# A change to a kernel

A Trainium2 kernel in raw Bass. Each change is traced through the code before it is run; then its result is given, and at the end why.

## The inputs

From the reference program:

~~~python
kernel_name = 'mk_vit_tower_postln_d2_tok_img1024_r4_f86a9c'
~~~

The reference program's inputs, by name, type and shape:

~~~text
x: float32 [32, 3, 96, 96]
L0_tok_W: float32 [256, 768]
L0_tok_b: float32 [256]
L0_tok_cls_token: float32 [1, 1, 256]
L0_tok_pos_embedding: float32 [1, 37, 256]
L0_attn_q_heads: float32 [256, 256]
L0_attn_k_heads: float32 [256, 256]
L0_attn_v_heads: float32 [256, 256]
L0_attn_output_proj: float32 [256, 256]
L0_ffn_Wr: float32 [8, 256]
L0_ffn_We: float32 [8, 256, 256]
L1_attn_w_q: float32 [16, 64, 256]
L1_attn_w_k: float32 [16, 64, 256]
L1_attn_w_v: float32 [16, 64, 256]
L1_attn_w_o: float32 [1024, 256]
L1_ffn_w_gate: float32 [1024, 256]
L1_ffn_w_up: float32 [1024, 256]
L1_ffn_w_down: float32 [256, 1024]
~~~

## The kernel

This version passes the check below. Parts that the changes do not touch are left out, as marked.

~~~python
from contextlib import ExitStack
import numpy as np
import concourse.bass as bass
from concourse import mybir
F32 = mybir.dt.float32
BF16 = mybir.dt.bfloat16
U32 = mybir.dt.uint32
ALU = mybir.AluOpType
ACT = mybir.ActivationFunctionType
AX = mybir.AxisListType
B, SIDE, PATCH, CH = 32, 96, 16, 3
PER_SIDE = SIDE // PATCH
S = PER_SIDE * PER_SIDE + 1
D = 256
PD = CH * PATCH * PATCH
IMG = 3
GT = IMG * S
NG = -(-B // IMG)
KP = PD // 128
KD = D // 128
H = 16
QUADS = 4
D0 = D // H
D1 = 64
W1 = H * D1
KO = W1 // 128
E = 8
CAP = int(S * 2 / E * 1.5) + 1
FF = 1024
KF = FF // 128
EPS = 1e-5
MASKED = -1e30
ROUND = 1.5 * 2.0 ** 23
def fillings(kind, numbers, ahead=0):
    return [(kind, u, ahead) for u in numbers]
A_SLOTS = (fillings("s0", (2, 3)) + fillings("p0", range(QUADS)) + fillings("o0", (0,)) + fillings("t0", (0,))
           + fillings("y0", (0,)) + fillings("h1t", (0,)) + fillings("logit", (0,)) + fillings("tok", (0,), 1)
           + fillings("moe", (0,)) + fillings("place", (0,)) + fillings("moe", (1, 2, 3)) + fillings("qk0", (0,), 1)
           + fillings("v0", (0,), 1) + fillings("s0", (0, 1), 1))
B_SLOTS = (fillings("qk1", range(4)) + fillings("v1", range(2)) + fillings("s1", range(QUADS))
           + fillings("p1", range(QUADS)) + fillings("o1", (0, 1)) + fillings("t1", (0,))
           + fillings("o1", (2, 3)) + fillings("y1", (0,)) + fillings("t1", (1,)) + fillings("xqt", (0,)) + fillings("gu", range(4)) + fillings("hqt", range(2))
           + fillings("h2t", (0,), 1) + fillings("down", (0,)))
A_BANKS, B_BANKS = 3, 5
assert len(A_SLOTS) % A_BANKS == 0 and len(B_SLOTS) % B_BANKS == 0
KINDS = list(dict.fromkeys(k for k, _, _ in A_SLOTS + B_SLOTS))
FILLS = {k: [x for x, _, _ in A_SLOTS + B_SLOTS].count(k) for k in KINDS}
def vit_tower(nc, xp, consts, pos, cls, tokb, tokw, qk0w, v0w, o0w, wr, we, qk1w, v1w, o1w, wg, wu, wd, out):
    ctx = ExitStack()
    with ctx:
        def sb(name, shape, dt=F32):
            return ctx.enter_context(nc.sbuf_tensor(name, shape, dt))
        def sem(name):
            return ctx.enter_context(nc.semaphore(name))
        cst = sb("cst", [128, 128 + 2 * GT + 2 + E])
        ident = cst[:, 0:128]
        mask_f = cst[0:GT, 128:128 + GT]
        before_f = cst[0:GT, 128 + GT:128 + 2 * GT]
        parity = cst[:, 128 + 2 * GT:130 + 2 * GT]
        iota = cst[0:GT, 130 + 2 * GT:130 + 2 * GT + E]
        ident_b = sb("ident_b", [128, 128], BF16)
        mask_b = sb("mask_b", [GT, 4, GT], BF16)
        before_b = sb("before_b", [GT, GT], BF16)
        ones = sb("ones", [128, 128])
        eps_t = sb("eps_t", [128, 1])
        mhalf = sb("mhalf", [128, 1])
        magic_t = sb("magic_t", [128, 1])
        pos_t = sb("pos_t", [128, KD, S])
        cls_t = sb("cls_t", [128, KD])
        tokb_t = sb("tokb_t", [128, KD])
        tokw_t = sb("tokw_t", [128, KP, D])
        qk0w_t = sb("qk0w_t", [128, KD, 2 * D])
        v0w_t = sb("v0w_t", [128, KD, D])
        o0w_t = sb("o0w_t", [128, KD, D])
        wr_t = sb("wr_t", [128, KD, E])
        we_t = sb("we_t", [128, KD, E * D])
        qk1w_t = sb("qk1w_t", [128, KD, 2 * W1])
        v1w_t = sb("v1w_t", [128, KD, W1])
        o1w_t = sb("o1w_t", [128, KO, D])
        wff = sb("wff", [128, 3, 2048])
        wq = sb("wq", [128, 3, 2048], BF16)
# ... lines 82 to 100 left out
        h1 = sb("h1", [GT, D])
        h1t = sb("h1t", [128, KD, GT])
        logit = sb("logit", [GT, E])
        top = sb("top", [GT, 8])
        top_at = sb("top_at", [GT, 8], U32)
# ... lines 106 to 122 left out
        nmax1 = sb("nmax1", [GT, H])
        p1 = sb("p1", [GT, H, GT])
        p1t = sb("p1t", [GT, H, GT])
        rsum1 = sb("rsum1", [GT, H])
        o1 = sb("o1", [GT, W1])
        o1t = sb("o1t", [128, KO, GT])
        z1 = sb("z1", [GT, D])
# ... lines 130 to 156 left out
        banks = [ctx.enter_context(nc.psum_tensor(f"bank{i}", [128, 512], F32)) for i in range(8)]
        full = {k: sem("full_" + k) for k in KINDS}
        drained = {k: sem("drained_" + k) for k in KINDS if k not in ("s0", "s1", "y0", "gu")}
        w_in = {k: sem("in_" + k) for k in
                ["const", "tok", "l0", "moe", "qk1", "v1", "o1", "ff"]}
        x_ready = sem("x_ready")
        out_done = sem("out_done")
        posb_sum = sem("posb_sum")
# ... lines 165 to 190 left out
        hidr0_ready, hidr_ready, hq_ready = sem("hidr0_ready"), sem("hidr_ready"), sem("hq_ready")
        def bank_of(stage, kind, u=0):
            slots, n, base = (A_SLOTS, A_BANKS, 0) if stage == "A" else (B_SLOTS, B_BANKS, A_BANKS)
            return banks[base + [x[:2] for x in slots].index((kind, u)) % n]
        def drained_when(kind, u, g):
            if kind in ("s0", "s1"):
                return shifted[int(kind[1])], QUADS * g + u + 1
            if kind == "y0":
                return h1_ready, g + 1
            if kind == "moe":
                return drained["moe"], E * g + 2 * u + 2
            if kind == "gu":
                return (relu_ready, hid_ready)[u % 2], 2 * g + u // 2 + 1
            return drained[kind], FILLS[kind] * g + u + 1
        def claim(pe, stage, kind, u, g):
            slots, n = (A_SLOTS, A_BANKS) if stage == "A" else (B_SLOTS, B_BANKS)
            at = [x[:2] for x in slots].index((kind, u))
            turn = g - slots[at][2]
            while True:
                at -= n
                if at < 0:
                    at, turn = at + len(slots), turn - 1
                k, v, ahead = slots[at]
                if not isinstance(g, int):
                    pe.wait_ge(*drained_when(k, v, turn + ahead))
                elif turn + ahead >= NG:
                    continue
                elif turn + ahead >= 0:
                    pe.wait_ge(*drained_when(k, v, turn + ahead))
                return bank_of(stage, kind, u)
        def later(g):
            return not (isinstance(g, int) and g == 0)
        block = ctx.enter_context(nc.Block())
        @block.sync
        def _(sp):
            sp.dma_start(cst[:, :], consts).then_inc(w_in["const"], 16)
            sp.dma_start(pos_t[:, :, :], pos).then_inc(w_in["const"], 16)
            sp.dma_start(cls_t[:, :], cls).then_inc(w_in["const"], 16)
            sp.dma_start(tokb_t[:, :], tokb).then_inc(w_in["const"], 16)
            sp.dma_start(tokw_t[:, :, :], tokw).then_inc(w_in["tok"], 16)
            sp.dma_start(x_in[:, :, :], xp[0]).then_inc(x_ready, 16)
            sp.dma_start(qk0w_t[:, :, :], qk0w).then_inc(w_in["l0"], 16)
            sp.dma_start(v0w_t[:, :, :], v0w).then_inc(w_in["l0"], 16)
            sp.dma_start(o0w_t[:, :, :], o0w).then_inc(w_in["l0"], 16)
            sp.dma_start(wr_t[:, :, :], wr).then_inc(w_in["moe"], 16)
            sp.dma_start(we_t[:, :, :], we).then_inc(w_in["moe"], 16)
            sp.wait_ge(full["tok"], 1)
            sp.dma_start(x_in[:, :, :], xp[1]).then_inc(x_ready, 16)
            sp.dma_start(wff[:, 0, :], wg).then_inc(w_in["ff"], 16)
            sp.dma_start(wff[:, 1, :], wu).then_inc(w_in["ff"], 16)
            sp.dma_start(wff[:, 2, :], wd).then_inc(w_in["ff"], 16)
            sp.dma_start(qk1w_t[:, :, :], qk1w).then_inc(w_in["qk1"], 16)
            sp.dma_start(v1w_t[:, :, :], v1w).then_inc(w_in["v1"], 16)
            sp.dma_start(o1w_t[:, :, :], o1w).then_inc(w_in["o1"], 16)
            def store(g):
                sp.wait_ge(out_ready, g + 1)
                sp.dma_start(out[g], res[:, :]).then_inc(out_done, 16)
            with sp.Fori(1, NG - 1) as g:
                sp.wait_ge(full["tok"], g + 1)
                sp.dma_start(x_in[:, :, :], xp[g + 1]).then_inc(x_ready, 16)
                store(g - 1)
            store(NG - 2)
            store(NG - 1)
            sp.wait_ge(out_done, 16 * NG)
        @block.tensor
        def _(pe):
            def mm(o, l, r, first=True, last=True):
                return nc.tensor.matmul(o, l, r, start=first, stop=last)
            def embed(g):
                ps = claim(pe, "A", "tok", 0, g)
                pe.wait_ge(x_ready, 16 * g + 16)
                for m in range(KD):
                    for k in range(KP):
                        last = mm(ps[:, m * GT:(m + 1) * GT], tokw_t[:, k, m * 128:(m + 1) * 128], x_in[:, k, :],
                                  k == 0, k == KP - 1)
                last.then_inc(full["tok"], 1)
            def project0(g):
                ps = claim(pe, "A", "qk0", 0, g)
                pe.wait_ge(drained["tok"], g + 1)
                for m in range(4):
                    for k in range(KD):
                        last = mm(ps[:, m * GT:(m + 1) * GT], qk0w_t[:, k, m * 128:(m + 1) * 128], h0t[:, k, :],
                                  k == 0, k == KD - 1)
                last.then_inc(full["qk0"], 1)
                ps = claim(pe, "A", "v0", 0, g)
                for k in range(KD):
                    last = mm(ps[0:GT, 0:D], h0t[:, k, :], v0w_t[:, k, :], k == 0, k == KD - 1)
                last.then_inc(full["v0"], 1)
            def mask(ps):
                mm(ps[0:GT, 0:4 * GT], ident_b[0:GT, 0:GT], mask_b[:, :, :], True, False)
            def scores0(g, j):
                ps = claim(pe, "A", "s0", j, g)
                if j == 0:
                    pe.wait_ge(drained["qk0"], g + 1)
                mask(ps)
                for i in range(4):
                    r = slice(32 * j, 32 * j + 32)
                    last = mm(ps[0:GT, i * GT:(i + 1) * GT], q0[r, i % 2, i // 2, :], k0[r, i // 2, :], False, i == 3)
                last.then_inc(full["s0"], 1)
            def flip_probs(g, layer, j):
                ps = claim(pe, "AB"[layer], f"p{layer}", j, g)
                pe.wait_ge(probs[layer], QUADS * g + j + 1)
                src = (p0, p1)[layer]
                for i in range(4):
                    last = nc.tensor.transpose(ps[0:GT, i * GT:(i + 1) * GT], src[:, 4 * j + i, :], ident[0:GT, 0:GT])
                last.then_inc(full[f"p{layer}"], 1)
            def mix0(g, j):
                if j == 0:
                    claim(pe, "A", "o0", 0, g)
                    pe.wait_ge(drained["v0"], g + 1)
                ps = bank_of("A", "o0")
                pe.wait_ge(drained["p0"], QUADS * g + j + 1)
                for h in range(4 * j, 4 * j + 4):
                    last = mm(ps[0:GT, h * (D0 + 1):(h + 1) * (D0 + 1)], p0t[:, h, :], v0[:, h, :])
                if j == QUADS - 1:
                    last.then_inc(full["o0"], 1)
            def out0_flip(g):
                ps = claim(pe, "A", "t0", 0, g)
                pe.wait_ge(drained["o0"], g + 1)
                for k in range(KD):
                    last = nc.tensor.transpose(ps[:, k * GT:(k + 1) * GT], o0[:, k * 128:(k + 1) * 128], ident[0:GT, 0:GT])
                last.then_inc(full["t0"], 1)
            def out0(g):
                ps = claim(pe, "A", "y0", 0, g)
                pe.wait_ge(drained["t0"], g + 1)
                for k in range(KD):
                    mm(ps[0:GT, 0:D], o0t[:, k, :], o0w_t[:, k, :], k == 0, False)
                for k in range(KD):
                    last = mm(ps[0:GT, k * 128:(k + 1) * 128], h0t[:, k, :], ident, False, k == KD - 1)
                last.then_inc(full["y0"], 1)
            def h1_flip(g):
                ps = claim(pe, "A", "h1t", 0, g)
                pe.wait_ge(h1_ready, g + 1)
                for k in range(KD):
                    last = nc.tensor.transpose(ps[:, k * GT:(k + 1) * GT], h1[:, k * 128:(k + 1) * 128], ident[0:GT, 0:GT])
                last.then_inc(full["h1t"], 1)
            def route(g):
                ps = claim(pe, "A", "logit", 0, g)
                pe.wait_ge(drained["h1t"], g + 1)
                for k in range(KD):
                    last = mm(ps[0:GT, 0:E], h1t[:, k, :], wr_t[:, k, :], k == 0, k == KD - 1)
                last.then_inc(full["logit"], 1)
            def experts(g, u):
                ps = claim(pe, "A", "moe", u, g)
                for k in range(KD):
                    last = mm(ps[0:GT, :], h1t[:, k, :], we_t[:, k, u * 512:(u + 1) * 512], k == 0, k == KD - 1)
                last.then_inc(full["moe"], 1)
            def places(g):
                ps = claim(pe, "A", "place", 0, g)
                pe.wait_ge(chosen_ready, g + 1)
                mm(ps[0:GT, 0:E], before_b[:, :], chosen[:, :]).then_inc(full["place"], 1)
            def h2_flip(g):
                ps = claim(pe, "B", "h2t", 0, g)
                pe.wait_ge(h2_ready, g + 1)
                for k in range(KD):
                    last = nc.tensor.transpose(ps[:, k * GT:(k + 1) * GT], h2[:, k * 128:(k + 1) * 128], ident[0:GT, 0:GT])
                last.then_inc(full["h2t"], 1)
            def project1(g, u):
                ps = claim(pe, "B", "qk1", u, g)
                if u == 0:
                    pe.wait_ge(drained["h2t"], g + 1)
                for m in range(4):
                    for k in range(KD):
                        c = (4 * u + m) * 128
                        last = mm(ps[:, m * GT:(m + 1) * GT], qk1w_t[:, k, c:c + 128], h2t[:, k, :], k == 0, k == KD - 1)
                last.then_inc(full["qk1"], 1)
            def values1(g, u):
                ps = claim(pe, "B", "v1", u, g)
                for k in range(KD):
                    last = mm(ps[0:GT, :], h2t[:, k, :], v1w_t[:, k, u * 512:(u + 1) * 512], k == 0, k == KD - 1)
                last.then_inc(full["v1"], 1)
            def scores1(g, j):
                ps = claim(pe, "B", "s1", j, g)
                pe.wait_ge(drained["qk1"], 4 * g + 2 * (j // 2) + 2)
                mask(ps)
                r = slice(64 * (j % 2), 64 * (j % 2) + 64)
                for i in range(4):
                    t = 4 * (j // 2) + i
                    last = mm(ps[0:GT, i * GT:(i + 1) * GT], q1[r, t, :], k1[r, t, :], False, i == 3)
                last.then_inc(full["s1"], 1)
            def mix1(g, j):
                ps = claim(pe, "B", "o1", j, g)
                if j == 0:
                    pe.wait_ge(drained["v1"], 2 * g + 2)
                pe.wait_ge(drained["p1"], QUADS * g + j + 1)
                for i in range(4):
                    h = 4 * j + i
                    last = mm(ps[0:GT, i * (D1 + 1):(i + 1) * (D1 + 1)], p1t[:, h, :], v1[:, h, :])
                last.then_inc(full["o1"], 1)
            def out1_flip(g, u):
                ps = claim(pe, "B", "t1", u, g)
                pe.wait_ge(drained["o1"], QUADS * g + 2 * u + 2)
                for i in range(4):
                    c = (4 * u + i) * 128
                    last = nc.tensor.transpose(ps[:, i * GT:(i + 1) * GT], o1[:, c:c + 128], ident[0:GT, 0:GT])
                last.then_inc(full["t1"], 1)
            def out1(g, half):
                ps = claim(pe, "B", "y1", 0, g) if half == 0 else bank_of("B", "y1")
                pe.wait_ge(drained["t1"], 2 * g + half + 1)
                for k in range(4 * half, 4 * half + 4):
                    last = mm(ps[0:GT, 0:D], o1t[:, k, :], o1w_t[:, k, :], k == 0, k == KO - 1)
                if half:
                    last.then_inc(full["y1"], 1)
            def xq_flip(g):
                ps = claim(pe, "B", "xqt", 0, g)[:, :].bitcast(BF16)
                pe.wait_ge(xq_ready, g + 1)
                for k in range(KD):
                    last = nc.tensor.transpose(ps[:, k * 112:k * 112 + GT], xq[:, k * 128:(k + 1) * 128], ident_b[0:GT, 0:GT])
                last.then_inc(full["xqt"], 1)
            def gate_up(g, u):
                ps = claim(pe, "B", "gu", u, g)
                if u == 0:
                    pe.wait_ge(drained["xqt"], g + 1)
                    pe.wait_ge(wq_ready, 3)
                w = (gate_q, up_q)[u % 2]
                for k in range(KD):
                    last = mm(ps[0:GT, :], xqt[:, k, :], w[:, k, (u // 2) * 512:(u // 2) * 512 + 512], k == 0, k == KD - 1)
                last.then_inc(full["gu"], 1)
            def hq_flip(g, u):
                ps = claim(pe, "B", "hqt", u, g)[:, :].bitcast(BF16)
                pe.wait_ge(hq_ready, 2 * g + u + 1)
                for i in range(4):
                    c = (4 * u + i) * 128
                    last = nc.tensor.transpose(ps[:, i * 112:i * 112 + GT], hq[:, c:c + 128], ident_b[0:GT, 0:GT])
                last.then_inc(full["hqt"], 1)
            def down(g):
                ps = claim(pe, "B", "down", 0, g)
                pe.wait_ge(drained["hqt"], 2 * g + 2)
                for k in range(KF):
                    last = mm(ps[0:GT, 0:D], hqt[:, k, :], down_q[:, k, :], k == 0, k == KF - 1)
                last.then_inc(full["down"], 1)
            def sum_sizes():
                pe.wait_ge(wabs_ready, 3)
                mm(bank_of("B", "xqt")[:, 0:3], ones[:, :], wabs[:, :]).then_inc(wsum_full, 1)
            def stage_a(g):
                embed(g)
                pe.wait_ge(w_in["l0"], 48)
                project0(g)
                pe.wait_ge(tables_ready, 6)
                for j in range(QUADS):
                    scores0(g, j)
                for j in range(QUADS):
                    flip_probs(g, 0, j)
                for j in range(QUADS):
                    mix0(g, j)
                out0_flip(g)
                out0(g)
                sum_sizes()
                h1_flip(g)
                pe.wait_ge(w_in["moe"], 32)
                route(g)
                embed(g + 1)
                experts(g, 0)
                places(g)
                experts(g, 1)
                experts(g, 2)
                experts(g, 3)
                project0(g + 1)
                scores0(g + 1, 0)
                scores0(g + 1, 1)
                h2_flip(g)
            def stage_b(g):
                for u in range(4):
                    project1(g, u)
                for u in range(2):
                    values1(g, u)
                for j in range(QUADS):
                    scores1(g, j)
                for j in range(QUADS):
                    flip_probs(g, 1, j)
                mix1(g, 0)
                mix1(g, 1)
                out1_flip(g, 0)
                mix1(g, 2)
                mix1(g, 3)
                out1(g, 0)
                out1_flip(g, 1)
                out1(g, 1)
                xq_flip(g)
                for u in range(4):
                    gate_up(g, u)
                for u in range(2):
                    hq_flip(g, u)
                down(g)
            def both(a, b, more=True):
                project1(b, 0)
                project1(b, 1)
                scores0(a, 2)
                project1(b, 2)
                scores0(a, 3)
                project1(b, 3)
                flip_probs(a, 0, 0)
                values1(b, 0)
                flip_probs(a, 0, 1)
                values1(b, 1)
                for j in range(QUADS):
                    scores1(b, j)
                    if j < 2:
                        flip_probs(a, 0, 2 + j)
                    mix0(a, j)
                for j in range(3):
                    flip_probs(b, 1, j)
                out0_flip(a)
                flip_probs(b, 1, 3)
                mix1(b, 0)
                mix1(b, 1)
                out0(a)
                out1_flip(b, 0)
                mix1(b, 2)
                mix1(b, 3)
                out1(b, 0)
                out1_flip(b, 1)
                h1_flip(a)
                out1(b, 1)
                route(a)
                if more:
                    embed(a + 1)
                experts(a, 0)
                places(a)
                experts(a, 1)
                xq_flip(b)
                experts(a, 2)
                experts(a, 3)
                for u in range(4):
                    gate_up(b, u)
                if more:
                    project0(a + 1)
                    scores0(a + 1, 0)
                    scores0(a + 1, 1)
                hq_flip(b, 0)
                hq_flip(b, 1)
                h2_flip(a)
                down(b)
            pe.wait_ge(w_in["const"], 64)
            pe.wait_ge(w_in["tok"], 16)
            stage_a(0)
            pe.wait_ge(wmean_ready, 1)
            pe.wait_ge(w_in["qk1"], 16)
            pe.wait_ge(w_in["v1"], 16)
            pe.wait_ge(w_in["o1"], 16)
            both(1, 0)
            with pe.Fori(2, NG - 1) as g:
                both(g, g - 1)
            both(NG - 1, NG - 2, more=False)
            stage_b(NG - 1)
        @block.scalar
        def _(act):
            def copy(o, i, scale=1.0):
                return nc.scalar.activation(o, i, ACT.Copy, scale=scale)
            def rows(ps, n):
                return ps[:, 0:n * GT].rearrange("p (k t) -> p k t", k=n)
            def keep_qk0(g):
                act.wait_ge(full["qk0"], g + 1)
                ps = rows(bank_of("A", "qk0"), 4)
                for par in range(2):
                    nc.scalar.activation(q0[:, par, :, :], ps[:, 0:2, :], ACT.Copy, scale=parity[:, par:par + 1])
                copy(k0[:, :, :], ps[:, 2:4, :]).then_inc(drained["qk0"], 1)
                act.wait_ge(full["v0"], g + 1)
                ps = bank_of("A", "v0")
                copy(v0[:, :, 0:D0], ps[0:GT, 0:D].rearrange("p (h d) -> p h d", h=H)).then_inc(drained["v0"], 1)
            def exponentials(g, layer, j):
                act.wait_ge(shifted[layer], QUADS * g + j + 1)
                p = (p0, p1)[layer][:, 4 * j:4 * j + 4, :]
                nc.scalar.activation(p, p, ACT.Exp).then_inc(probs[layer], 1)
            def keep_flipped(g, layer, j):
                act.wait_ge(full[f"p{layer}"], QUADS * g + j + 1)
                ps = bank_of("AB"[layer], f"p{layer}", j)
                copy((p0t, p1t)[layer][:, 4 * j:4 * j + 4, :], rows(ps, 4)[0:GT]).then_inc(drained[f"p{layer}"], 1)
            def keep_rows(g, stage, kind, dst, n, u=0, per=1):
                act.wait_ge(full[kind], per * g + u + 1)
                copy(dst, rows(bank_of(stage, kind, u), n)).then_inc(drained[kind], 1)
            def keep_qk1(g, u):
                act.wait_ge(full["qk1"], 4 * g + u + 1)
                ps = rows(bank_of("B", "qk1", u), 4)
                dst = (q1, k1)[u % 2][:, 4 * (u // 2):4 * (u // 2) + 4, :]
                copy(dst, ps, D1 ** -0.5 if u % 2 == 0 else 1.0).then_inc(drained["qk1"], 1)
            def keep_v1(g, u):
                act.wait_ge(full["v1"], 2 * g + u + 1)
                ps = bank_of("B", "v1", u)
                copy(v1[:, 8 * u:8 * u + 8, 0:D1], ps[0:GT, :].rearrange("p (h d) -> p h d", h=8)).then_inc(drained["v1"], 1)
            def gap_exp(g):
                act.wait_ge(gap_ready, g + 1)
                nc.scalar.activation(egap[:, :], gap[:, :], ACT.Exp).then_inc(egap_ready, 1)
            def round_x(g):
                act.wait_ge(xscale_ready, g + 1)
                nc.scalar.activation(xr[:, :], h3[:, :], ACT.Identity, scale=xscale[:, :], bias=magic_t[0:GT, :]).then_inc(xr_ready, 1)
            def keep_xqt(g):
                act.wait_ge(full["xqt"], g + 1)
                ps = bank_of("B", "xqt")[:, :].bitcast(BF16)[:, 0:KD * 112].rearrange("p (k t) -> p k t", k=KD)
                copy(xqt[:, :, :], ps[:, :, 0:GT]).then_inc(drained["xqt"], 1)
            def relu_gate(g, half):
                act.wait_ge(full["gu"], 4 * g + 2 * half + 1)
                if later(g):
                    act.wait_ge(hid_ready, 2 * g)
                nc.scalar.activation(relu[:, half, :], bank_of("B", "gu", 2 * half)[0:GT, :], ACT.Relu).then_inc(relu_ready, 1)
                act.wait_ge(relu_ready, 2 * g + half + 1)
                nc.scalar.activation(relu[:, half, :], relu[:, half, :], ACT.Square).then_inc(relu2_ready, 1)
            def round_h1(g):
                act.wait_ge(hscale_ready, g + 1)
                nc.scalar.activation(hidr[:, 512:1024], hid[:, 1, :], ACT.Identity, scale=hscale[:, :],
                                     bias=magic_t[0:GT, :]).then_inc(hidr_ready, 1)
            def keep_hqt(g, u):
                act.wait_ge(full["hqt"], 2 * g + u + 1)
                ps = bank_of("B", "hqt", u)[:, :].bitcast(BF16)[:, 0:4 * 112].rearrange("p (k t) -> p k t", k=4)
                copy(hqt[:, 4 * u:4 * u + 4, :], ps[:, :, 0:GT]).then_inc(drained["hqt"], 1)
            def ternary_round(i):
                if i == 0:
                    act.wait_ge(winv_ready, 1)
                nc.scalar.activation(wff[:, i, :], wff[:, i, :], ACT.Identity, scale=winv[:, i:i + 1], bias=magic_t[:, :]).then_inc(wround, 1)
            def stage_a(g):
# ... lines 601 to 603 left out
                for j in range(QUADS):
                    keep_flipped(g, 0, j)
                keep_rows(g, "A", "t0", o0t[:, :, :], KD)
                keep_rows(g, "A", "h1t", h1t[:, :, :], KD)
                ternary_round(0)
                gap_exp(g)
                ternary_round(1)
                ternary_round(2)
                keep_qk0(g + 1)
                exponentials(g + 1, 0, 0)
                keep_rows(g, "B", "h2t", h2t[:, :, :], KD)
                exponentials(g + 1, 0, 1)
            def stage_b(g):
                for u in range(4):
                    keep_qk1(g, u)
                for u in range(2):
                    keep_v1(g, u)
                for j in range(QUADS):
                    exponentials(g, 1, j)
                for j in range(QUADS):
                    keep_flipped(g, 1, j)
                for u in range(2):
                    keep_rows(g, "B", "t1", o1t[:, 4 * u:4 * u + 4, :], 4, u, 2)
                round_x(g)
                keep_xqt(g)
                relu_gate(g, 0)
                relu_gate(g, 1)
                round_h1(g)
                keep_hqt(g, 0)
                keep_hqt(g, 1)
            def both(a, b, more=True):
                keep_qk1(b, 0)
                keep_qk1(b, 1)
                exponentials(a, 0, 2)
                keep_qk1(b, 2)
                exponentials(a, 0, 3)
                keep_qk1(b, 3)
                keep_flipped(a, 0, 0)
                keep_v1(b, 0)
                keep_flipped(a, 0, 1)
                keep_v1(b, 1)
                for j in range(QUADS):
                    if j < 2:
                        keep_flipped(a, 0, 2 + j)
                    exponentials(b, 1, j)
                for j in range(3):
                    keep_flipped(b, 1, j)
                keep_rows(a, "A", "t0", o0t[:, :, :], KD)
                keep_flipped(b, 1, 3)
                keep_rows(b, "B", "t1", o1t[:, 0:4, :], 4, 0, 2)
                keep_rows(b, "B", "t1", o1t[:, 4:8, :], 4, 1, 2)
                keep_rows(a, "A", "h1t", h1t[:, :, :], KD)
                gap_exp(a)
                round_x(b)
                keep_xqt(b)
                relu_gate(b, 0)
                relu_gate(b, 1)
                if more:
                    keep_qk0(a + 1)
                round_h1(b)
                keep_hqt(b, 0)
                keep_hqt(b, 1)
                keep_rows(a, "B", "h2t", h2t[:, :, :], KD)
                if more:
                    exponentials(a + 1, 0, 0)
                    exponentials(a + 1, 0, 1)
            act.wait_ge(w_in["const"], 64)
            act.wait_ge(tables_ready, 6)
            stage_a(0)
            both(1, 0)
            with act.Fori(2, NG - 1) as g:
                both(g, g - 1)
            both(NG - 1, NG - 2, more=False)
            stage_b(NG - 1)
        @block.vector
        def _(dve):
            def keep_h0t(g):
                dve.wait_ge(full["tok"], g + 1)
                ps = bank_of("A", "tok")[:, 0:KD * GT].rearrange("p (k i s) -> p k i s", k=KD, i=IMG)
                for k in range(KD):
                    last = nc.vector.tensor_tensor(h0t[:, k, :].rearrange("p (i s) -> p i s", i=IMG), ps[:, k],
                                                   pos_t[:, k:k + 1, :].to_broadcast([128, IMG, S]), ALU.add)
                last.then_inc(drained["tok"], 1)
            def shift(g, layer, j):
                dve.wait_ge(full[f"s{layer}"], QUADS * g + j + 1)
                ps = bank_of("AB"[layer], f"s{layer}", j)[0:GT, 0:4 * GT].rearrange("p (h t) -> p h t", h=4)
                nm = (nmax0, nmax1)[layer][:, 4 * j:4 * j + 4]
                nc.vector.tensor_reduce(nm, ps, AX.X, ALU.max, negate=True).then_inc(nmax_ready[layer], 1)
                dve.wait_ge(nmax_ready[layer], QUADS * g + j + 1)
                nc.vector.tensor_tensor(
                    (p0, p1)[layer][:, 4 * j:4 * j + 4, :], ps, nm.unsqueeze(2).to_broadcast([GT, 4, GT]), ALU.add
                ).then_inc(shifted[layer], 1)
                dve.wait_ge(shifted[layer], QUADS * g + j + 1)
            def normalise(g, layer, j, heads, width, dst):
                kind = f"o{layer}"
                per = FILLS[kind]
                dve.wait_ge(full[kind], per * g + j + 1)
                ps = bank_of("AB"[layer], kind, j)[0:GT, 0:heads * (width + 1)].rearrange("p (h d) -> p h d", h=heads)
                rs = (rsum0, rsum1)[layer][:, heads * j:heads * (j + 1)]
                nc.vector.reciprocal(rs, ps[:, :, width]).then_inc(rsum_ready[layer], 1)
                dve.wait_ge(rsum_ready[layer], per * g + j + 1)
                nc.vector.tensor_tensor(dst.rearrange("p (h d) -> p h d", h=heads), ps[:, :, 0:width],
                                        rs.unsqueeze(2).to_broadcast([GT, heads, width]), ALU.mult).then_inc(drained[kind], 1)
            def variance(g, i, src):
                nc.vector.bn_stats(stats[:, i, :], src).then_inc(ln_stats[i], 1)
                dve.wait_ge(ln_stats[i], g + 1)
                dve.nop(nofuse=True)
                nc.vector.bn_aggr(mv[:, i, :], stats[:, i, :]).then_inc(ln_var[i], 1)
            def standardise(g, i, dst, src):
                dve.wait_ge(ln_var[i], g + 1)
                dve.wait_ge(ln_rstd[i], g + 1)
                return nc.vector.tensor_scalar(dst, src, mv[:, i, 0:1], rstd[:, i:i + 1], ALU.subtract, ALU.mult)
            def norm0_front(g):
                dve.wait_ge(full["y0"], g + 1)
                variance(g, 0, bank_of("A", "y0")[0:GT, 0:D])
            def norm0_back(g):
                standardise(g, 0, h1[:, :], bank_of("A", "y0")[0:GT, 0:D]).then_inc(h1_ready, 1)
            def choose(g):
                dve.wait_ge(full["logit"], g + 1)
                dve.nop(nofuse=True)
                lg = bank_of("A", "logit")[0:GT, 0:E]
                nc.vector.max(top[:, :], lg).then_inc(top_ready, 1)
                dve.wait_ge(top_ready, g + 1)
                dve.nop(nofuse=True)
                nc.vector.max_index(top_at[:, :], top[:, :], lg).then_inc(drained["logit"], 1)
                nc.vector.tensor_tensor(gap[:, :], top[:, 1:2], top[:, 0:1], ALU.subtract).then_inc(gap_ready, 1)
                dve.wait_ge(drained["logit"], g + 1)
                nc.vector.tensor_copy(top_atf[:, :], top_at[:, 0:2]).then_inc(atf_ready, 1)
                dve.wait_ge(atf_ready, g + 1)
# ... lines 733 to 736 left out
            def gate_sum(g):
                dve.wait_ge(egap_ready, g + 1)
                nc.vector.tensor_scalar(esum[:, :], egap[:, :], 1.0, None, ALU.add).then_inc(esum_ready, 1)
                nc.vector.scalar_tensor_tensor(gate1[:, :], second[:, :], egap[:, :], first[:, :], ALU.mult, ALU.add).then_inc(gate1_ready, 1)
            def gate_share(g):
                dve.wait_ge(esum_ready, g + 1)
                nc.vector.reciprocal(share[:, :], esum[:, :]).then_inc(share_ready, 1)
            def gate_softmax(g):
                dve.wait_ge(share_ready, g + 1)
                dve.wait_ge(gate1_ready, g + 1)
                nc.vector.tensor_scalar(gate2[:, :], gate1[:, :], share[:, :], None, ALU.mult).then_inc(gate2_ready, 1)
            def gate_keep(g):
                dve.wait_ge(full["place"], g + 1)
                dve.wait_ge(gate2_ready, g + 1)
                nc.vector.scalar_tensor_tensor(gates[:, :], bank_of("A", "place")[0:GT, 0:E], float(CAP), gate2[:, :],
                                               ALU.is_lt, ALU.mult).then_inc(drained["place"], 1)
            def add_experts(g, u):
                dve.wait_ge(full["moe"], 4 * g + u + 1)
                if u == 0:
                    dve.wait_ge(drained["place"], g + 1)
                ps = bank_of("A", "moe", u)
                for i in range(2):
                    e = 2 * u + i
                    if e > 0:
                        dve.wait_ge(drained["moe"], E * g + e)
                    nc.vector.scalar_tensor_tensor(acc[:, :], ps[0:GT, i * D:(i + 1) * D], gates[:, e:e + 1],
                                                   (h1 if e == 0 else acc)[:, :], ALU.mult, ALU.add).then_inc(drained["moe"], 1)
            def norm1_front(g):
                dve.wait_ge(drained["moe"], E * g + E)
                variance(g, 1, acc[:, :])
            def norm1_back(g):
                standardise(g, 1, h2[:, :], acc[:, :]).then_inc(h2_ready, 1)
            def norm2_front(g):
                dve.wait_ge(full["y1"], g + 1)
                nc.vector.tensor_tensor(z1[:, :], bank_of("B", "y1")[0:GT, 0:D], h2[:, :], ALU.add).then_inc(drained["y1"], 1)
                dve.wait_ge(drained["y1"], g + 1)
                variance(g, 2, z1[:, :])
            def norm2_back(g):
                standardise(g, 2, h3[:, :], z1[:, :]).then_inc(h3_ready, 1)
            def x_max(g):
                dve.wait_ge(h3_ready, g + 1)
                nc.vector.tensor_reduce(xmax[:, :], h3[:, :], AX.X, ALU.max, apply_absolute_value=True).then_inc(xmax_ready, 1)
            def x_step(g):
                dve.wait_ge(xmax_ready, g + 1)
                nc.vector.tensor_scalar(xstep[:, :], xmax[:, :], EPS, 1.0 / 127.0, ALU.max, ALU.mult).then_inc(xstep_ready, 1)
            def x_scale(g):
                dve.wait_ge(xstep_ready, g + 1)
                nc.vector.reciprocal(xscale[:, :], xstep[:, :]).then_inc(xscale_ready, 1)
            def x_quantised(g):
                dve.wait_ge(xr_ready, g + 1)
                nc.vector.tensor_scalar(xq[:, :], xr[:, :], ROUND, 127.0, ALU.subtract, ALU.min).then_inc(xq_ready, 1)
            def h_step(g):
                nc.vector.tensor_tensor(xstep2[:, :], xstep[:, :], xstep[:, :], ALU.mult).then_inc(xstep2_ready, 1)
                dve.wait_ge(xstep2_ready, g + 1)
                nc.vector.scalar_tensor_tensor(hstep[:, :], xstep2[:, :], xstep[:, :], gu_size[0:GT, :], ALU.mult, ALU.mult).then_inc(hstep_ready, 1)
            def h_least(g):
                dve.wait_ge(hstep_ready, g + 1)
                nc.vector.tensor_scalar(hstep127[:, :], hstep[:, :], 127.0 / EPS, None, ALU.mult).then_inc(hstep127_ready, 1)
                dve.wait_ge(hstep127_ready, g + 1)
                nc.vector.reciprocal(hleast[:, :], hstep127[:, :]).then_inc(hleast_ready, 1)
            def hidden(g, half):
                dve.wait_ge(full["gu"], 4 * g + 2 * half + 2)
                dve.wait_ge(relu2_ready, 2 * g + half + 1)
                nc.vector.tensor_tensor(hid[:, half, :], relu[:, half, :], bank_of("B", "gu", 2 * half + 1)[0:GT, :], ALU.mult).then_inc(hid_ready, 1)
                dve.wait_ge(hid_ready, 2 * g + half + 1)
                nc.vector.tensor_reduce(hmax[:, half:half + 1], hid[:, half, :], AX.X, ALU.max, apply_absolute_value=True).then_inc(hmax_ready, 1)
            def h_size0(g):
                dve.wait_ge(hmax_ready, 2 * g + 1)
                dve.wait_ge(hleast_ready, g + 1)
                nc.vector.tensor_scalar(hmax0[:, :], hmax[:, 0:1], 1.0 / 127.0, hleast[:, :], ALU.mult, ALU.max).then_inc(hmax0_ready, 1)
            def h_scale(g):
                dve.wait_ge(hmax_ready, 2 * g + 2)
                dve.wait_ge(hmax0_ready, g + 1)
                nc.vector.tensor_scalar(hsize[:, :], hmax[:, 1:2], 1.0 / 127.0, hmax0[:, :], ALU.mult, ALU.max).then_inc(hsize_ready, 1)
                dve.wait_ge(hsize_ready, g + 1)
                nc.vector.reciprocal(hscale[:, :], hsize[:, :]).then_inc(hscale_ready, 1)
            def round_h0(g):
                dve.wait_ge(hscale_ready, g + 1)
                nc.vector.tensor_scalar(hidr[:, 0:512], hid[:, 0, :], hscale[:, :], ROUND, ALU.mult, ALU.add).then_inc(hidr0_ready, 1)
            def y_step(g):
                nc.vector.scalar_tensor_tensor(ystep[:, :], hsize[:, :], hstep[:, :], wmean[0:GT, 2:3], ALU.mult, ALU.mult).then_inc(ystep_ready, 1)
            def quantise_h(g, half):
                c = slice(half * 512, half * 512 + 512)
                dve.wait_ge((hidr0_ready, hidr_ready)[half], g + 1)
                nc.vector.tensor_scalar(hq[:, c], hidr[:, c], ROUND, 127.0, ALU.subtract, ALU.min).then_inc(hq_ready, 1)
            def norm3(g):
                dve.wait_ge(full["down"], g + 1)
                dve.wait_ge(ystep_ready, g + 1)
                nc.vector.scalar_tensor_tensor(z2[:, :], bank_of("B", "down")[0:GT, 0:D], ystep[:, :], h3[:, :],
                                               ALU.mult, ALU.add).then_inc(drained["down"], 1)
                dve.wait_ge(drained["down"], g + 1)
                variance(g, 3, z2[:, :])
                if later(g):
                    dve.wait_ge(out_done, 16 * g)
                standardise(g, 3, res[:, :], z2[:, :]).then_inc(out_ready, 1)
            def stage_a(g):
                keep_h0t(g)
                for j in range(QUADS):
                    shift(g, 0, j)
                ternary_sums()
                normalise(g, 0, 0, H, D0, o0[:, :])
                norm0_front(g)
                ternary_sizes()
                norm0_back(g)
                choose(g)
                gate_sum(g)
                gate_share(g)
                gate_softmax(g)
                ternary_clip(0)
                gate_keep(g)
                keep_h0t(g + 1)
                ternary_clip(1)
                for u in range(4):
                    add_experts(g, u)
                norm1_front(g)
                norm1_back(g)
                shift(g + 1, 0, 0)
                shift(g + 1, 0, 1)
                ternary_clip(2)
                dve.wait_ge(gu_size_ready, 1)
            def stage_b(g):
                for j in range(QUADS):
                    shift(g, 1, j)
                for j in range(QUADS):
                    normalise(g, 1, j, 4, D1, o1[:, 256 * j:256 * j + 256])
                norm2_front(g)
                norm2_back(g)
                x_max(g)
                x_step(g)
                x_scale(g)
                x_quantised(g)
                h_step(g)
                h_least(g)
                hidden(g, 0)
                h_size0(g)
                hidden(g, 1)
                h_scale(g)
                round_h0(g)
                y_step(g)
                quantise_h(g, 0)
                quantise_h(g, 1)
                norm3(g)
            def both(a, b, more=True):
                for j in range(2, QUADS):
                    shift(a, 0, j)
                for j in range(QUADS):
                    shift(b, 1, j)
                normalise(a, 0, 0, H, D0, o0[:, :])
                for j in range(2):
                    normalise(b, 1, j, 4, D1, o1[:, 256 * j:256 * j + 256])
                norm0_front(a)
                for j in range(2, 4):
                    normalise(b, 1, j, 4, D1, o1[:, 256 * j:256 * j + 256])
                norm0_back(a)
                norm2_front(b)
# ... lines 892 to 898 left out
                x_scale(b)
                if more:
                    keep_h0t(a + 1)
                h_step(b)
                x_quantised(b)
# ... lines 904 to 918 left out
                quantise_h(b, 1)
                if more:
                    shift(a + 1, 0, 0)
                    shift(a + 1, 0, 1)
                norm3(b)
            def ternary_sums():
                dve.wait_ge(w_in["ff"], 48)
                for i in range(3):
                    nc.vector.tensor_reduce(wabs[:, i:i + 1], wff[:, i, :], AX.X, ALU.add, apply_absolute_value=True).then_inc(wabs_ready, 1)
            def ternary_sizes():
                dve.wait_ge(wsum_full, 1)
                nc.vector.tensor_scalar(wmean[:, :], bank_of("B", "xqt")[:, 0:3], 1.0 / (D * FF), EPS, ALU.mult, ALU.max).then_inc(wmean_ready, 1)
                dve.wait_ge(wmean_ready, 1)
                nc.vector.reciprocal(winv[:, :], wmean[:, :]).then_inc(winv_ready, 1)
                nc.vector.tensor_tensor(gu_sq[:, :], wmean[:, 0:1], wmean[:, 0:1], ALU.mult).then_inc(gu_sq_ready, 1)
                dve.wait_ge(gu_sq_ready, 1)
                nc.vector.tensor_tensor(gu_size[:, :], gu_sq[:, :], wmean[:, 1:2], ALU.mult).then_inc(gu_size_ready, 1)
            def ternary_clip(i):
                dve.wait_ge(wround, i + 1)
                nc.vector.tensor_scalar(wff[:, i, :], wff[:, i, :], ROUND + 1.0, ROUND - 1.0, ALU.min, ALU.max).then_inc(wclip, 1)
# ... lines 939 to 954 left out
            with dve.Fori(2, NG - 1) as g:
                both(g, g - 1)
            both(NG - 1, NG - 2, more=False)
            stage_b(NG - 1)
        @block.gpsimd
        def _(pool):
            def deviation(g, i):
                pool.wait_ge(ln_var[i], g + 1)
                pool.nop(nofuse=True)
                nc.gpsimd.tensor_scalar(lnv[:, i:i + 1], mv[:, i, 1:2], EPS, None, ALU.add).then_inc(ln_log[i], 1)
                pool.wait_ge(ln_log[i], g + 1)
                nc.gpsimd.tensor_tensor(rstd[:, i:i + 1], lnv[:, i:i + 1], mhalf[0:GT, :], ALU.pow).then_inc(ln_rstd[i], 1)
            pool.wait_ge(tables_ready, 6)
            deviation(0, 0)
            deviation(0, 1)
            for i in range(3):
                pool.wait_ge(wclip, i + 1)
                nc.gpsimd.tensor_scalar(wq[:, i, :], wff[:, i, :], ROUND, None, ALU.subtract).then_inc(wq_ready, 1)
            with pool.Fori(1, NG) as g:
                deviation(g, 0)
                deviation(g - 1, 2)
                deviation(g, 1)
                deviation(g - 1, 3)
            deviation(NG - 1, 2)
            deviation(NG - 1, 3)
_ORDER = ["xp", "consts", "pos", "cls", "tokb", "tokw", "qk0w", "v0w", "o0w", "wr", "we", "qk1w", "v1w", "o1w", "wg", "wu", "wd"]
def kernel(**inputs):
# ... lines 982 to 984 left out
    def rows(w, k):
        return np.ascontiguousarray(w.reshape(k, 128, -1).transpose(1, 0, 2))
# ... lines 987 to 1003 left out
    def pair(w, half):
        w = w.transpose(2, 0, 1)
        order = [8 * half + i + 4 * z for i in range(4) for z in range(2)]
        return w[:, order, :].reshape(D, -1)
# ... lines 1008 to 1029 left out
    for name in _ORDER:
        v = np.ascontiguousarray(data[name])
        arrays[f"in_{name}"] = v
        args.append(nc.dram_tensor(f"in_{name}", v.shape, mybir.dt.from_np(v.dtype), kind="ExternalInput").ap())
    out = nc.dram_tensor("tokens_out", (NG, GT, D), F32, kind="ExternalOutput").ap()
# ... lines 1035 to 1038 left out
~~~

## The check

Each version is built for the chip and then run in the instruction-level simulator with its race detector on. The run must end, and the outputs must be finite and agree with the reference within bounds. A version can fail by a data race, a semaphore race, a deadlock, NaN or inf, wrong values, a read of memory that it has not written, or a refusal by the build. The simulator fills memory that was never written with NaN and refuses most reads of bytes that still belong to an earlier tile. The race detector takes semaphore waits and drains, with what follows from them, as order. Queue order serves between TensorE's matmuls and transposes, except in the row-tile case below; on another engine it does not order a compute instruction's write after an earlier compute instruction's read, whatever the distance. It also counts as data races, when nothing orders them, two engines on one PSUM bank and 32-partition quadrant, reads included; two matmuls from different row tiles of one tiling mode into one bank and quadrant; and two Pool instructions in which different Q7 cores both read or both write the same 16 partitions, the cores being counted from each operand's start partition. A wait on an engine's compute instruction covers its earlier compute instructions. Most reads of SBUF or PSUM bytes last written under another tensor's name are refused, padding included.

## Change 1, to the kernel above

~~~diff
--- before.py
+++ after.py
@@ -34,11 +34,11 @@
 def fillings(kind, numbers, ahead=0):
     return [(kind, u, ahead) for u in numbers]
 A_SLOTS = (fillings("s0", (2, 3)) + fillings("p0", range(QUADS)) + fillings("o0", (0,)) + fillings("t0", (0,))
-           + fillings("y0", (0,)) + fillings("h1t", (0,)) + fillings("logit", (0,)) + fillings("tok", (0,), 1)
+           + fillings("y0", (0,)) + fillings("h1t", (0,)) + fillings("tok", (0,), 1) + fillings("logit", (0,))
            + fillings("moe", (0,)) + fillings("place", (0,)) + fillings("moe", (1, 2, 3)) + fillings("qk0", (0,), 1)
            + fillings("v0", (0,), 1) + fillings("s0", (0, 1), 1))
 B_SLOTS = (fillings("qk1", range(4)) + fillings("v1", range(2)) + fillings("s1", range(QUADS))
-           + fillings("p1", range(QUADS)) + fillings("o1", (0, 1)) + fillings("t1", (0,))
+           + fillings("p1", range(3)) + fillings("o1", (0,)) + fillings("p1", (3,)) + fillings("o1", (1,)) + fillings("t1", (0,))
            + fillings("o1", (2, 3)) + fillings("y1", (0,)) + fillings("t1", (1,)) + fillings("xqt", (0,)) + fillings("gu", range(4)) + fillings("hqt", range(2))
            + fillings("h2t", (0,), 1) + fillings("down", (0,)))
 A_BANKS, B_BANKS = 3, 5
@@ -256,14 +256,17 @@
         def _(pe):
             def mm(o, l, r, first=True, last=True):
                 return nc.tensor.matmul(o, l, r, start=first, stop=last)
-            def embed(g):
-                ps = claim(pe, "A", "tok", 0, g)
-                pe.wait_ge(x_ready, 16 * g + 16)
-                for m in range(KD):
+            def embed(g, halves=(0, 1)):
+                if halves[0] == 0:
+                    claim(pe, "A", "tok", 0, g)
+                    pe.wait_ge(x_ready, 16 * g + 16)
+                ps = bank_of("A", "tok")
+                for m in halves:
                     for k in range(KP):
                         last = mm(ps[:, m * GT:(m + 1) * GT], tokw_t[:, k, m * 128:(m + 1) * 128], x_in[:, k, :],
                                   k == 0, k == KP - 1)
-                last.then_inc(full["tok"], 1)
+                if halves[-1] == KD - 1:
+                    last.then_inc(full["tok"], 1)
             def project0(g):
                 ps = claim(pe, "A", "qk0", 0, g)
                 pe.wait_ge(drained["tok"], g + 1)
@@ -272,6 +275,7 @@
                         last = mm(ps[:, m * GT:(m + 1) * GT], qk0w_t[:, k, m * 128:(m + 1) * 128], h0t[:, k, :],
                                   k == 0, k == KD - 1)
                 last.then_inc(full["qk0"], 1)
+            def values0(g):
                 ps = claim(pe, "A", "v0", 0, g)
                 for k in range(KD):
                     last = mm(ps[0:GT, 0:D], h0t[:, k, :], v0w_t[:, k, :], k == 0, k == KD - 1)
@@ -426,6 +430,7 @@
                 embed(g)
                 pe.wait_ge(w_in["l0"], 48)
                 project0(g)
+                values0(g)
                 pe.wait_ge(tables_ready, 6)
                 for j in range(QUADS):
                     scores0(g, j)
@@ -438,14 +443,15 @@
                 sum_sizes()
                 h1_flip(g)
                 pe.wait_ge(w_in["moe"], 32)
+                embed(g + 1)
                 route(g)
-                embed(g + 1)
                 experts(g, 0)
                 places(g)
                 experts(g, 1)
                 experts(g, 2)
                 experts(g, 3)
                 project0(g + 1)
+                values0(g + 1)
                 scores0(g + 1, 0)
                 scores0(g + 1, 1)
                 h2_flip(g)
@@ -456,9 +462,10 @@
                     values1(g, u)
                 for j in range(QUADS):
                     scores1(g, j)
-                for j in range(QUADS):
+                for j in range(3):
                     flip_probs(g, 1, j)
                 mix1(g, 0)
+                flip_probs(g, 1, 3)
                 mix1(g, 1)
                 out1_flip(g, 0)
                 mix1(g, 2)
@@ -490,9 +497,9 @@
                     mix0(a, j)
                 for j in range(3):
                     flip_probs(b, 1, j)
+                mix1(b, 0)
+                flip_probs(b, 1, 3)
                 out0_flip(a)
-                flip_probs(b, 1, 3)
-                mix1(b, 0)
                 mix1(b, 1)
                 out0(a)
                 out1_flip(b, 0)
@@ -501,20 +508,25 @@
                 out1(b, 0)
                 out1_flip(b, 1)
                 h1_flip(a)
+                if more:
+                    embed(a + 1, (0,))
                 out1(b, 1)
                 route(a)
                 if more:
-                    embed(a + 1)
+                    embed(a + 1, (1,))
                 experts(a, 0)
                 places(a)
                 experts(a, 1)
                 xq_flip(b)
                 experts(a, 2)
                 experts(a, 3)
-                for u in range(4):
+                for u in range(3):
                     gate_up(b, u)
                 if more:
                     project0(a + 1)
+                gate_up(b, 3)
+                if more:
+                    values0(a + 1)
                     scores0(a + 1, 0)
                     scores0(a + 1, 1)
                 hq_flip(b, 0)
@@ -646,10 +658,9 @@
                     if j < 2:
                         keep_flipped(a, 0, 2 + j)
                     exponentials(b, 1, j)
-                for j in range(3):
+                for j in range(QUADS):
                     keep_flipped(b, 1, j)
                 keep_rows(a, "A", "t0", o0t[:, :, :], KD)
-                keep_flipped(b, 1, 3)
                 keep_rows(b, "B", "t1", o1t[:, 0:4, :], 4, 0, 2)
                 keep_rows(b, "B", "t1", o1t[:, 4:8, :], 4, 1, 2)
                 keep_rows(a, "A", "h1t", h1t[:, :, :], KD)
@@ -842,9 +853,9 @@
                 gate_sum(g)
                 gate_share(g)
                 gate_softmax(g)
+                keep_h0t(g + 1)
                 ternary_clip(0)
                 gate_keep(g)
-                keep_h0t(g + 1)
                 ternary_clip(1)
                 for u in range(4):
                     add_experts(g, u)
~~~

### Trace

1. The diff, hunk by hunk.
   - `A_SLOTS`: `tok` and `logit` swap, so PSUM bank assignments and claim predecessors change.
   - `B_SLOTS`: `o1` 0 moves ahead of `p1` 3.
   - `embed`: takes `halves`; touches bank `tok`, `x_ready`, `full["tok"]`.
   - `project0`: split into `project0` and `values0`.
   - PE `stage_a`: `values0` calls added; `embed(g + 1)` now precedes `route`.
   - PE `stage_b`: `mix1(g, 0)` now precedes `flip_probs(g, 1, 3)`.
   - PE `both`: `mix1(b, 0)`, `flip_probs(b, 1, 3)`, `out0_flip(a)` reordered; embed split around `out1(b, 1)` and `route(a)`; `project0(a + 1)` before `gate_up(b, 3)`, `values0` after it.
   - ACT `both`: all four `keep_flipped(b, 1, j)` precede the `t0` copy.
   - DVE `stage_a`: `keep_h0t(g + 1)` precedes `ternary_clip(0)` and `gate_keep`.

2. A slots: 0-1 `s0` 2,3; 2-5 `p0`; 6 `o0`; 7 `t0`; 8 `y0`; 9 `h1t`; 10 `tok`; 11 `logit`; 12 `moe` 0; 13 `place`; 14-16 `moe` 1-3; 17 `qk0`; 18 `v0`; 19-20 `s0` 0,1. That is 21, divisible by 3. `tok` moves to bank 1 after `t0`, and `logit` to bank 2 after `y0`. `place` now follows `tok`, and `moe` 1 follows `logit`. All other predecessors stand.

3. Is bank order equal to PE order? In `both` the calls are out0_flip (bank 1), out0 (2), h1_flip (0), embed half 0 (1), route (2), embed half 1 (1), experts 0 (0), places (1), experts 1 (2). Only `route`, on bank 2, and `out1`, on a B bank, fall between the embed halves. The order agrees.

4. `embed(a + 1, (0,))` claims with `turn` = a, so it waits for `drained["t0"]` >= a+1, the ACT copy out of bank 1. Half 1 has no claim, but nobody else takes bank 1 between. Its group starts with `k == 0` on columns 111:222. By the Trainium skill a starting matmul clears bits over the whole bank, not data; half 0 is already finished, so its sums stand. The increment sits on the last matmul of m=1, so `full["tok"]` still rises once per trip, and the `x_in` reload waits for both halves.

5. First trip: `embed(0)` has turn -1, so it does not wait. `scores0(0, 0)` uses slot 19, bank 1, and its predecessor `moe` 3 at turn -1 gives no wait either. Could it overwrite `tok` 0 while DVE reads it? `project0(0)` earlier on PE has `pe.wait_ge(drained["tok"], g + 1)`, so DVE is done with bank 1.

6. `place` claim: predecessor `tok` with ahead 1 gives `drained["tok"]` >= a+2, meaning `keep_h0t(a + 1)` must run before anything DVE does that waits on `full["place"]`. In `stage_a(0)` PE waits for 2; DVE now runs `keep_h0t(1)` before `gate_keep(0)`, and it needs `full["tok"]` 2, issued before `route`. `embed(1)` needs `x_ready` 32, whose load follows `full["tok"]` 1. No cycle.

7. In DVE `both`, `keep_h0t(a + 1)` is printed after `x_scale(b)`; `gate_keep(a)` is in left-out lines. Before `x_scale`, seven lines (892 to 898) are hidden. They must contain norm2_back, x_max and x_step. `gate_keep` there would also need choose, gate_sum, gate_share and gate_softmax ahead, making eight calls. With one call a line, `gate_keep` falls after `keep_h0t`. The count supports no cycle, though the lines are unseen.

8. Last trip, a = 10, NG = 11: the `tok` predecessor has turn 11 and is skipped by `continue`; slot 7 `t0` is used, wait 11. The symbolic loop has a up to 9, so `tok` 10 exists.

9. `moe` 1 on bank 2 waits for `drained["logit"]` a+1, incremented by `max_index`. The tail of `choose` (lines 733 to 736) is unseen, but `places` waits on `chosen_ready` before `experts(a, 1)`. `logit` waits on `h1_ready`, DVE's last read of `y0`. Closed.

10. `h0t`: `keep_h0t(a + 1)` overwrites what `out0(a)` reads as residual. It waits for `full["tok"]` a+2, and that matmul follows `out0(a)` on PE, so the wait covers the read. `values0(a + 1)` reads it after `project0` has waited for `drained["tok"]`.

11. B slots: 13 `o1` 0, 14 `p1` 3, 15 `o1` 1, 16 `t1` 0, 17-18 `o1` 2,3, 19 `y1`; 30 in all. `o1` 0 is on bank 6 after `s1` 2, waiting `shifted[1]` 4g+3; `p1` 3 is on bank 7 after `s1` 3, waiting 4g+4. `o1` 3 waits `drained["o1"]` 4g+1, and `y1` waits `drained["p1"]` 4g+4. PE order in `both` and `stage_b` matches. `bank_of` serves ACT and DVE from the same table. `xqt` stays at slot 21, so `sum_sizes` keeps its bank.

12. Does ACT follow? PE issues flips 0-2, `mix1(b, 0)`, flip 3, then `out0_flip(a)`. `mix1(b, 0)` needs `drained["p1"]` 4b+1 and `drained["v1"]` 2b+2, both copied by ACT without anything from later on PE. ACT then takes flips 0-3 and `t0`. `out0_flip` needs `drained["o0"]`, which DVE does before `normalise(b, 1, 0)`. No cycle.

13. `project0(a + 1)` before `gate_up(b, 3)`: its claim waits `drained["moe"]` 8a+4, so `add_experts(a, 1)` must not sit behind `hidden(b, 1)`, which needs `full["gu"]` 4b+4. That order is in lines 904 to 918, left out. Printed facts: `experts(a, 2)` already demands `add_experts(a, 0)` before any gate matmul. `values0`, which needs `add_experts(a, 2)`, stays after `gate_up(b, 3)`. Nothing printed places `add_experts(a, 1)` late, and the verdict does not rest on a guess there.

14. ACT beside that: `relu_gate(b, 1)` needs only `full["gu"]` 4b+3, issued before `project0`. `keep_qk0(a + 1)` then waits for `full["qk0"]` and `full["v0"]`, both issued without needing later ACT work. In `stage_a`, `values0(1)` claims bank 0 after `moe` 2, drained by DVE adds that need only `ternary_round` 0 and 1. Closed.

15. Weighing: no printed fault. The riskiest new access is the `place` write into bank 1 after `tok`, closed by `drained["tok"]` >= a+2 with `keep_h0t` ahead of `gate_keep`. The residual risk is a deadlock from the unseen DVE order in `both`. The forecast is a pass.

Verdict before the run: it passes the check (chance of passing: 85 in 100).

### Result

The version passed the check.

## Why change 1 passed

A near version deadlocked:

~~~text
DeadlockException: Deadlock detected!
simulate(): machine quiescent with 17 timeline(s) still parked — deadlock:
  core 0 I-1473: parked on SemWait { wait: SyncWait { sync_type: semaphore, id: 110, ant_name: Some("full_qk0"), wait_mode: sem_ge_imm, wait_value: Some(2), wait_reg: None }, receive_overhead_ns: 8 }
  core 0 I-1903: parked on SemWait { wait: SyncWait { sync_type: semaphore, id: 109, ant_name: Some("full_place"), wait_mode: sem_ge_imm, wait_value: Some(1), wait_reg: None }, receive_overhead_ns: 11 }
[cut]
~~~

From that version to this one:

~~~diff
--- before.py
+++ after.py
@@ -854,7 +854,7 @@
                 gate_share(g)
                 gate_softmax(g)
+                keep_h0t(g + 1)
                 ternary_clip(0)
                 gate_keep(g)
-                keep_h0t(g + 1)
                 ternary_clip(1)
                 for u in range(4):
~~~

The tightest place is DVE `stage_a(0)`. With `tok` moved just before `logit` in `A_SLOTS`, `place` (slot 13) follows `tok` (slot 10) on one bank. `claim` for `place` therefore waits `drained["tok"]` >= g+2, which is 2 for g = 0, before PE can issue the matmul that raises `full["place"]`.

Only `keep_h0t(1)` brings `drained["tok"]` to 2. In the near version it stood after `gate_keep(g)`, which waits `full["place"]` >= 1. So PE waited on DVE and DVE on PE. The message shows an instruction parked on `full_place` at 1, which is `gate_keep(0)`'s wait. The one parked on `full_qk0` at 2 is likely ACT's `keep_qk0(1)`, downstream of the stalled PE.

Here `keep_h0t(g + 1)` comes before `ternary_clip(0)` and `gate_keep(g)`. It needs `full["tok"]` 2, and PE issues `embed(g + 1)` before `route(g)`, hence before `places(g)`. The cycle is open. The deciding rule is in the code: the slot table makes the wait, and each engine's program order must satisfy it. In `both`, the printed `keep_h0t(a + 1)` must likewise precede `gate_keep(a)`; that place is left out, and the pass settles it for the simulator.

On a chip. No chip run of this version is shown, and a pass in the simulator leaves that open.

The trace in hindsight. The forecast was right. Step 6 decided it: it derives `drained["tok"]` >= a+2 for `place` and checks that `keep_h0t(1)` precedes `gate_keep(0)`, the two lines whose order deadlocked the near version. Recounted, the numbers hold: 21 A slots, `place` three after `tok`, 30 B slots, `logit` after `y0`, `moe` 1 after `logit`. Step 14 says "only" twice too strongly: `relu_gate(b, 1)` also waits `hid_ready` >= 2b on later trips, raised on the trip before, and the adds in `stage_a` also need ACT's `gap_exp(g)` through `gates`, which ACT issues before `ternary_round(1)`. Its conclusion stands. Step 7 rested on a line count over left-out lines, and steps 9 and 13 met left-out lines in `choose` and `both`. The pass settles those ordering doubts in the simulator.

To carry over. When a slot table is reordered so that a bank's previous filling changes, recompute each new claim's semaphore and value. Then check that the engine raising it does so before its own wait on the new filling, prologue included.
